# A change to a kernel

A Trainium2 kernel in raw Bass. Each change is traced through the code before it is run; then its result is given, and at the end why.

## The inputs

From the reference program:

~~~python
kernel_name = 'mk_gnn_preln_d4_gnn_r16_82a6d6'
~~~

The reference program's inputs, by name, type and shape:

~~~text
x: float32 [6250, 256]
src: int32 [106250]
dst: int32 [106250]
edge_attr_10: float32 [106250, 10]
edge_attr_4: float32 [106250, 4]
edge_weight: float32 [106250]
node_vec1: float32 [6250, 1]
L0_gnn_W_li0: float32 [64, 64]
L0_gnn_W_li1: float32 [64, 64]
L0_gnn_W_lm0: float32 [64, 64]
L0_gnn_W_lm1: float32 [64, 64]
L0_gnn_W_mlp1: float32 [10, 100]
L0_gnn_W_mlp2: float32 [100, 256]
L0_gnn_W_lo0: float32 [128, 64]
L0_gnn_W_lo1: float32 [128, 64]
L1_gnn_W: float32 [4, 256, 64]
L1_gnn_att: float32 [4, 128]
L2_gnn_w_nbr: float32 [256, 256]
L2_gnn_w_own: float32 [256, 256]
L2_gnn_bias: float32 [256]
L3_gnn_Wq: float32 [256, 256]
L3_gnn_bq: float32 [256]
L3_gnn_Wk: float32 [256, 256]
L3_gnn_bk: float32 [256]
L3_gnn_Wv: float32 [256, 256]
L3_gnn_bv: float32 [256]
L3_gnn_Wo: float32 [256, 256]
L3_gnn_bo: float32 [256]
L3_gnn_W1: float32 [256, 512]
L3_gnn_b1: float32 [512]
L3_gnn_W2: float32 [512, 256]
L3_gnn_b2: float32 [256]
L3_gnn_bn1_g: float32 [256]
L3_gnn_bn1_b: float32 [256]
L3_gnn_bn2_g: float32 [256]
L3_gnn_bn2_b: float32 [256]
~~~

## The kernel

This version passes the check below. Parts that the changes do not touch are left out, as marked.

~~~python
import math
import numpy as np
N = 6250
D = 256
E = 106250
P = 128
NT = 2 * math.ceil(N / P / 2)
NP = NT * P
FULL, REST = N // P, N % P
ET = math.ceil(E / P)
EPAD = ET * P
U, U2 = 8, 16
# ... lines 13 to 19 left out
MUL = 64
NBAS, NHID = 10, 100
# ... lines 22 to 24 left out
def build(nc, a, out):
# ... lines 26 to 32 left out
    ds = bass.ds
    def dram(name, shape, dt=F32):
        return nc.dram_tensor(name, shape, dt).ap()
    stages = []
    class Stage(ExitStack):
# ... lines 38 to 42 left out
        def sb(self, name, shape, dt=F32):
            return self.enter_context(nc.sbuf_tensor(name + self.tag, list(shape), dt))
# ... lines 45 to 51 left out
        def sem(self, name):
            handle = nc.alloc_semaphore(name + self.tag)
            self.sems.append(handle)
            return handle
        def __exit__(self, *exc):
            if self.sems and exc[0] is None:
# ... lines 58 to 60 left out
    def chain(eng, sem, base=0):
# ... lines 62 to 66 left out
        return link
    dst_pad, src_pad, w_pad = dram("dst_pad", [EPAD], I32), dram("src_pad", [EPAD], I32), dram("w_pad", [EPAD])
    a4_pad, a10_pad = dram("a4_pad", [EPAD * 4]), dram("a10_pad", [EPAD * NBAS])
# ... lines 70 to 76 stand in the diff
    rel_rows = dram("step_rel", [KP, P], BF16)
    turned3 = dram("turned3", [2, P, NP])
    base0, x1, x3 = dram("base0", [NP, D]), dram("x1", [NP, D]), dram("x3", [NP, D])
    top = Stage()
    with top:
# ... lines 82 to 92 left out
        rstd, shift = top.sb("rstd", [P, NT]), top.sb("shift", [P, NT])
# ... lines 94 to 135 left out
        def adder(dve, acc, pM, R, s_m, s_acc, node):
            def do(k, j):
# ... lines 138 to 140 left out
                nc.vector.tensor_tensor(at, at, pM[j % R][:, :], ALU.add).then_inc(s_acc, 1)
            return do
        def edge_attention(H, tab, whole, W, node_sc, slope, zero_to, loops):
# ... lines 144 to 148 left out
            with Stage() as se:
                G = se.sb("G", [P, 2 * C, W])
                pS = se.enter_context(nc.psum_tensor("pS" + se.tag, [P, SLOTS * 512], F32))
# ... lines 152 to 175 left out
                s_R, s_f, s_bt, s_al, s_msg, s_m, s_out, s_rs, s_v, s_z, s_rows = (
                    se.sem(n) for n in ("s_R", "s_f", "s_bt", "s_al", "s_msg", "s_m", "s_out", "s_rs", "s_v", "s_z", "s_rows"))
# ... lines 178 to 198 left out
                with nc.Block() as block:
# ... lines 200 to 235 left out
                    def _(dve):
# ... lines 237 to 330 left out
                        def rescale(b_):
# ... lines 332 to 335 left out
                            row = pS[:, ds(at[0], 1), 0:W]
# ... lines 337 to 386 left out
                    def _(act):
                        def copied(b_, j):
# ... lines 389 to 391 left out
                            nc.scalar.activation(tile(whole, to[j]), sum_of(of[j]), ACT.Copy).then_inc(s_out, 1)
# ... lines 393 to 395 left out
                        to, of = {}, {}
# ... lines 397 to 502 left out
        def edge_sum(u, rows, acc, hT, srcT, w_own, bias):
            with Stage() as se:
                G = se.sb("G", [P, RING, D])
                stepT = se.sb("stepT", [1, 2, KP], I32)
                R = 4
                one = [se.sb(f"one{j}", [P, P]) for j in range(R)]
                pM = [se.ps(f"pM{j}", [P, D]) for j in range(R)]
                pO = [se.ps(f"pO{j}", [P, D]) for j in range(2)]
                w_sb, b_sb = se.sb("w_sb", [P, 2, D]), se.sb("b_sb", [1, D])
                s_w, s_o = se.sem("s_w"), se.sem("s_o")
# ... lines 513 to 521 left out
                with nc.Block() as block:
# ... lines 523 to 529 left out
                    def _(dve):
# ... lines 531 to 535 left out
                        def add(k, j):
# ... lines 537 to 539 left out
                            nc.vector.tensor_tensor(at, at, pM[j % R][:, :], ALU.add).then_inc(s_acc, 1)
                            n = own_at(k)
                            if n is not None:
                                dve.wait_ge(s_o, n + 1)
                                dve.wait_ge(s_acc, added(k))
                                nc.vector.tensor_tensor(acc[:, n, :], acc[:, n, :], pO[n % 2][:, :], ALU.add).then_inc(s_acc, 1)
                        steps(dve, u, (AHEAD, load), (0, mark), (LAG, add))
                    @block.sync
                    def _(sp):
                        sp.dma_start(w_sb[:, :, :], w_own.rearrange("(c p) n -> p c n", p=P)).then_inc(s_w, 16)
                        sp.dma_start(b_sb[:, :], bias.rearrange("(a n) -> a n", a=1)).then_inc(s_w, 16)
# ... lines 551 to 555 left out
                    def _(pe):
                        pe.wait_ge(s_w, 32)
# ... lines 558 to 565 left out
                        def scatter(k, j):
# ... lines 567 to 573 left out
                            nc.tensor.matmul(pM[j % R][:, :], one[j % R][:, :], tile(G, slot[j]), start=True, stop=True).then_inc(s_m, 1)
                            n = own_at(k)
                            if n is not None:
                                freed(pe, s_acc, added(EVERY * (n - 1) - 1) + 1 if n >= 2 else 0)
                                nc.tensor.matmul(pO[n % 2][:, :], ones[0:1, :], b_sb[0:1, :], start=True, stop=False)
                                for c in range(2):
                                    ins = nc.tensor.matmul(pO[n % 2][:, :], hT[:, n, c * P:(c + 1) * P], w_sb[:, c, :], start=False, stop=(c == 1))
# ... lines 581 to 585 left out
            link(nc.vector.tensor_scalar(t, t, -0.5, 1.5, ALU.mult, ALU.add))
            link(nc.vector.tensor_tensor(r, r, t, ALU.mult))
        def tile(t, n):
# ... lines 589 to 595 stand in the diff
                yT = [st.sb(f"yT{j}", [P, D]) for j in range(NY)]
# ... lines 597 to 603 stand in the diff
                row = [st.sb(f"row{j}", [P, RW]) for j in range(2)]
                aux = [st.sb(f"aux{j}", [P, D]) for j in range(2)]
                s_w, s_y, s_t, s_yt, s_o, s_ae, s_de = (st.sem(n) for n in ("s_w", "s_y", "s_t", "s_yt", "s_o", "s_ae", "s_de"))
# ... lines 607 to 610 left out
                if beside is not None:
                    beside.begin(st)
                loads = []
                n_st = len(store)
                AH = 8 if beside is None else 12
                def turned_rows(n, j):
                    return yT[n % NY][:, :] if keep is None else tile(keep, n)
                with nc.Block() as block:
                    @block.sync
                    def _(sp):
# ... lines 621 to 623 left out
                        for dst, src in load(w_sb, b_sb):
                            loads.append(sp.dma_start(dst, src).then_inc(s_w, 16))
                        def out_rows(n, j):
                            for m in (0, 1) if n == 0 else (n + 1,):
                                if spill is not None and m < NT:
                                    sp.wait_ge(s_yt, m + 1)
                                    sp.dma_start(spill[:, :, m * P:(m + 1) * P].rearrange("c p e -> p c e"),
                                                 yT[m % NY][:, :].rearrange("p (c e) -> p c e", c=2)).then_inc(s_spill[m % NY], 16)
# ... lines 632 to 634 left out
                            for dst, src in store:
                                sp.dma_start(dst(n), src(row[j], aux[j])).then_inc(s_st[j], 16)
# ... lines 637 to 655 left out
                    def _(pool):
                        link = chain(pool, s_ln)
                        link(pool.memset(expo[:, :], -0.5))
                        def scales(g):
# ... lines 660 to 674 left out
                            pool.tensor_tensor(shift[:, at], mean[:, at], rstd[:, at], ALU.mult).then_inc(s_sh, 1)
                        for n in range(NT + GT):
                            if finish is not None and n < NT:
                                finish.second(pool, n)
                            if n >= GT and n % GT == 0:
                                scales(n // GT - 1)
                                if beside is not None:
                                    beside.rest(pool, n // GT - 2)
                    @block.scalar
                    def _(act):
                        if saved is not None:
                            act.dma_start(*saved).then_inc(s_sv, 16)
                        def norm(n, j):
                            if beside is not None:
                                beside.copies(act, n)
# ... lines 690 to 697 stand in the diff
                        def end(n, j):
                            act.wait_ge(s_o, n + 1)
                            freed(act, s_st[j], 8 * n_st * (n - j))
                            act_end(act, n, j, pO[j], row[j], aux[j]).then_inc(s_ae, 1)
                        for n in range(-AH - 6, NT + 2):
                            if finish is not None:
                                finish.scalar(act, n + AH + 6)
                            if 0 <= n < NT:
                                norm(n, n % 2)
                            if turn_on_act and 0 <= n - 1 < NT:
# ... lines 708 to 711 left out
                    def _(dve):
                        def statistics(n):
                            if finish is not None:
                                finish.ready(dve, n)
                            nc.vector.bn_stats(bn[:, n, :], tile(x_sb, n)).then_inc(s_bn, 1)
                        def turned(n, j):
# ... lines 718 to 722 left out
                            nc.vector.tensor_copy(turned_rows(n, j), pT[j][:, :]).then_inc(s_yt, 1)
                        def end(n, j):
                            dve.wait_ge(s_o, n + 1)
                            freed(dve, s_st[j], 8 * n_st * (n - j))
                            dve_end(dve, n, j, pO[j], row[j], aux[j], s_ae, b_sb).then_inc(s_de, 1)
                        if finish is not None:
                            finish.prepare(dve)
                        for n in range(-AH - 4, NT + 2):
                            if finish is not None:
                                finish.vector(dve, n + AH)
                            if 0 <= n + AH < NT:
                                statistics(n + AH)
                            if 0 <= n < NT:
                                if beside is not None:
                                    beside.lowest(dve, n)
                                if not turn_on_act:
                                    turned(n, n % 2)
                            if 0 <= n - 2 and dve_end is not None:
# ... lines 741 to 747 stand in the diff
                            for c in range(2):
                                ins = nc.tensor.transpose(pT[j][:, c * P:(c + 1) * P], y[j][:, c * P:(c + 1) * P], ident[:, :])
                            ins.then_inc(s_t, 1)
                        def multiply(n, j):
                            pe.wait_ge(s_yt, n + 1)
# ... lines 753 to 759 stand in the diff
                            ins.then_inc(s_o, 1)
                        if finish is not None:
                            finish.weights(pe)
                        for n in range(-AH - 5, NT + 1):
                            if finish is not None:
                                finish.tensor(pe, n + AH)
                            if 0 <= n < NT:
                                turn(n, n % 2)
                            if 0 <= n - 1:
                                multiply(n - 1, (n - 1) % 2)
        with Stage() as st0:
            a4S = st0.sb("a4S", [P, 4, KP])
            attr = st0.sb("attr", [P, NT])
            sc_f = st0.sb("sc_f", [P, NT])
            sc_m = st0.sb("sc_m", [P, NT])
# ... lines 775 to 789 stand in the diff
                    frow, trow = rowA[0:1, 0:ET], rowB[0:1, 0:ET]
                    kcol, tk, nk, nkc, base = (sx.sb(n, [P, KB]) for n in ("kcol", "tk", "nk", "nkc", "base"))
                    tki, nki = sx.sb("tki", [P, KB], I32), sx.sb("nki", [P, KB], I32)
                    slot, etile = sx.sb("slot", [P, 3, KB], I32), sx.sb("etile", [P, 2, KB], I32)
                    relK, dstK = sx.sb("relK", [P, KB, P]), sx.sb("dstK", [P, KB, P])
                    recK = sx.sb("recK", [P, KB, 5, P])
                    relH = sx.sb("relH", [P, KB, P], BF16)
                    many = dstK[0:1, :, :].rearrange("a b k -> a (b k)")
                    gdst, gsrc, gw = sx.sb("gdst", [P, KB, P], I32), sx.sb("gsrc", [P, KB, P], I32), sx.sb("gw", [P, KB, P])
                    g4 = [sx.sb(f"g4_{j}", [P, 4 * P]) for j in range(2)]
                    hiO = [sx.sb(f"hiO{z}", [P, HC, HI], BF16) for z in range(2)]
                    loO = [sx.sb(f"loO{z}", [P, HC, LO], BF16) for z in range(2)]
                    digits = sx.sb("digits", [P, LO, KP // LO])
                    lanes = sx.sb("lanes", [NG, 2, LO, HI, LO])
                    nodeG, nhG = sx.sb("nodeG", [NG, 2, LO]), sx.sb("nhG", [NG, 2, LO, NT])
                    col = sx.sb("col", [P, 3, KB])
                    deg, degt = sx.sb("deg", [P, NT]), sx.sb("degt", [P, NT])
                    pB = [sx.ps(f"pB{j}", [P, 512]) for j in range(2)]
                    pT = [sx.ps(f"pT{j}", [P, 512]) for j in range(4)]
                    pC, pZ = sx.ps("pC", [P, NT]), sx.ps("pZ", [P, 512])
# ... lines 810 to 816 stand in the diff
                    s_pc, s_deg, s_sq, s_col, s_cr, s_rr, s_join, s_jc, s_out, s_rec = (
                        sx.sem(n) for n in ("s_pc", "s_deg", "s_sq", "s_col", "s_cr", "s_rr", "s_join", "s_jc", "s_out", "s_rec"))
                    s_x, s_a = sx.sem("s_x"), sx.sem("s_a")
                    def rows_of(t):
                        return t.rearrange("(t q) -> t q", t=ET)
                    with nc.Block() as block:
                        @block.sync
                        def _(sp):
# ... lines 825 to 827 left out
                            for dst, src, w in ((dst_pad, a["dst"], 1), (src_pad, a["src"], 1), (w_pad, a["edge_weight"], 1),
                                                (a4_pad, a["edge_attr_4"].rearrange("e c -> (e c)"), 4),
                                                (a10_pad, a["edge_attr_10"].rearrange("e c -> (e c)"), NBAS)):
                                sp.dma_start(dst[0:E * w].rearrange("(a b) -> a b", a=50 * w),
                                             src.rearrange("(a b) -> a b", a=50 * w)).then_inc(s_pad, 16)
                            sp.wait_ge(s_zero, 3)
                            sp.dma_start(dst_pad[E:EPAD].rearrange("(a b) -> a b", a=1), padi[0:1, 0, 0:EPAD - E]).then_inc(s_pad, 16)
                            sp.dma_start(src_pad[E:EPAD].rearrange("(a b) -> a b", a=1), padi[0:1, 1, 0:EPAD - E]).then_inc(s_pad, 16)
# ... lines 836 to 847 stand in the diff
                                sp.dma_start(attr[:, 0:FULL], vec[0:FULL * P].rearrange("(t p) -> p t", p=P)).then_inc(s_a, 16)
                                sp.dma_start(attr[0:REST, FULL:FULL + 1], vec[FULL * P:N].rearrange("(p o) -> p o", o=1)).then_inc(s_a, 16)
                            sp.wait_ge(s_nd, 3)
                            with nc.allow_non_contiguous_dma(reason="896 step entries"):
                                sp.dma_start(node_i.rearrange("(b p) -> p b", p=P), nki[:, :]).then_inc(s_ndd, 16)
                                sp.dma_start(node_f.rearrange("(b p) -> p b", p=P), nkc[:, :]).then_inc(s_ndd, 16)
                                for q in range(3):
# ... lines 855 to 865 stand in the diff
                            with nc.allow_non_contiguous_dma(reason="896 step entries"):
                                sp.dma_start(nodeG[:, :, :], node_f.rearrange("(h g s) -> g h s", h=2, s=LO)).then_inc(s_ndr, 16)
                            sp.wait_ge(s_gw, 16 * KB)
                            sp.dma_start(x_sb[:, 0:FULL, :], a["x"][0:FULL * P, :].rearrange("(t p) c -> p t c", p=P)).then_inc(s_x, 16)
                            sp.wait_ge(s_zero, 6)
                            sp.dma_start(x_sb[0:REST, FULL, :], a["x"][FULL * P:N, :]).then_inc(s_x, 16)
                            sp.wait_ge(s_rel, KB + 1)
                            sp.dma_start(rel_rows.rearrange("(b p) e -> p b e", p=P), relH[:, :, :]).then_inc(s_rec, 16)
                            sp.wait_ge(s_out, 1)
                            sp.dma_start(rec.rearrange("(b p) w e -> p b w e", p=P), recK[:, :, :, :]).then_inc(s_rec, 16)
# ... lines 876 to 882 stand in the diff
                        def _(pool):
                            pool.iota(kcol[:, :], [[P, KB]], base=0, channel_multiplier=1,
                                      allow_small_or_imprecise_dtypes=True).then_inc(s_const, 1)
# ... lines 886 to 894 left out
                            pool.wait_ge(s_tk, 1)
# ... lines 896 to 908 left out
                                                        bass.IndirectOffsetOnAxis(ap=tki[:, b:b + 1], axis=0)).then_inc(s_g10[b % 2], 16)
                        @block.vector
                        def _(dve):
# ... lines 912 to 918 stand in the diff
                            nc.vector.memset(nodeR[0:1, 0:LAG], 0)
                            link = chain(dve, s_v)
# ... lines 921 to 932 left out
                            nc.vector.tensor_copy(tki[:, :], tk[:, :]).then_inc(s_tk, 1)
# ... lines 934 to 940 left out
                            nc.vector.tensor_scalar(etile[:, 0, :], tk[:, :], 1.0, None, ALU.add).then_inc(s_nd, 1)
                            nc.vector.tensor_scalar(etile[:, 1, :], etile[:, 1, :], RING - 1, None, ALU.bitwise_and).then_inc(s_nd, 1)
                            nc.vector.tensor_copy(nki[:, :], nkc[:, :]).then_inc(s_nd, 1)
# ... lines 944 to 974 left out
                            dve.wait_ge(s_ndr, 48)
# ... lines 976 to 1023 left out
                        def _(pe):
                            pe.wait_ge(s_zero, 7)
# ... lines 1026 to 1089 left out
                        def _(act):
# ... lines 1091 to 1122 left out
                                nc.scalar.activation(lanes[:, h, :, :, :].rearrange("g s i l -> g l s i"),
                                                     pT[h][0:NG, :].rearrange("g (l s i) -> g l s i", l=LO, s=LO), ACT.Copy).then_inc(s_ln, 1)
                            act.wait_ge(s_deg, 2)
# ... lines 1126 to 1137 stand in the diff
                        self.part = [st.sb(f"part{j}", [P, 3, NBAS, P], BF16) for j in range(KB)]
                        self.s_hi, self.s_rest, self.s_mid, self.s_low, self.s_r10 = (
                            st.sem(n) for n in ("s_hi", "s_rest", "s_mid", "s_low", "s_r10"))
                    def copies(self, act, n):
                        for b in range(5) if n == 0 else [n // 2 + 4] if n in (2, 4) else []:
                            nc.scalar.activation(self.part[b][:, 0, :, :], c10[b], ACT.Copy).then_inc(self.s_hi, 1)
                        b = (n - 8) // GT
                        if n % GT == 8 % GT and 0 <= b < KB:
                            act.wait_ge(self.s_rest, b + 1)
                            nc.scalar.activation(self.part[b][:, 1, :, :], c10[b], ACT.Copy).then_inc(self.s_mid, 1)
                    def rest(self, pool, b):
                        if 0 <= b < KB:
                            pool.wait_ge(self.s_hi, b + 1)
                            pool.tensor_tensor(c10[b], c10[b], self.part[b][:, 0, :, :], ALU.subtract).then_inc(self.s_rest, 1)
                    def lowest(self, dve, n):
                        b = (n - 10) // GT
                        if n % GT == 0 and 0 <= b < KB:
                            dve.wait_ge(self.s_mid, b + 1)
                            nc.vector.tensor_tensor(self.part[b][:, 2, :, :], c10[b], self.part[b][:, 1, :, :], ALU.subtract).then_inc(self.s_low, 1)
                    def stores(self, sp, n):
                        b = (n - 13) // GT
                        if n % GT == 3 and 0 <= b < KB:
                            sp.wait_ge(self.s_low, b + 1)
# ... lines 1161 to 1171 stand in the diff
                    NQ, GS, NZ = K // 4, 8, 3
                    G = se.sb("G", [P, GS, D])
                    KW = 96
                    w1, wr = se.sb("w1", [KW, NHID]), se.sb("wr", [KW, NHID])
# ... lines 1176 to 1185 left out
                    pM = [se.ps(f"pM{j}", [P, 2 * D]) for j in range(2)]
                    pI = se.ps("pI", [P, P])
                    s_w, s_z, s_c, s_i, s_y, s_v, s_p = (se.sem(n) for n in ("s_w", "s_z", "s_c", "s_i", "s_y", "s_v", "s_p"))
# ... lines 1189 to 1192 left out
                    s_zero, s_w9 = se.sem("s_zero"), se.sem("s_w9")
# ... lines 1194 to 1202 left out
                    with nc.Block() as block:
                        @block.sync
                        def _(sp):
                            sp.wait_ge(s_w9, 1)
                            for r in range(3):
                                for i in range(3):
                                    at = 32 * r + NBAS * i
                                    sp.dma_start(w1[at:at + NBAS, :], a["L0_gnn_W_mlp1"]).then_inc(s_w, 16)
                            for q, c in enumerate((0, 1, 3, 2)):
                                sp.dma_start(w2s[:, q * MUL:(q + 1) * MUL], a["L0_gnn_W_mlp2"][:, c * MUL:(c + 1) * MUL]).then_inc(s_w, 16)
                            for q in range(NQ):
# ... lines 1214 to 1216 left out
                                for r in range(3):
                                    sp.dma_start(a10T[q % 2][32 * r:32 * r + 3 * NBAS, :, :], rec10[4 * q:4 * q + 4, :, :].rearrange("s c e -> c s e")).then_inc(s_a[q % 2], 16)
                                if q == 0:
                                    sp.wait_ge(s_zero, 1)
# ... lines 1221 to 1224 left out
                        def _(pool):
                            def two(q):
                                pool.wait_ge(s_y, 4 * q + 4)
# ... lines 1228 to 1237 left out
                        def _(act):
                            def silu(q):
                                if 0 <= q < NQ:
                                    act.wait_ge(s_h, q + 1)
                                    freed(act, s_e, 4 * q - 4)
                                    nc.scalar.activation(hid[q % 2][:, :, :], pH[:, :, :], ACT.Silu, scale=1 / math.sqrt(NBAS)).then_inc(s_hs, 1)
                            def vectors(q, s):
                                if 0 <= q < NQ:
# ... lines 1246 to 1254 left out
                                    for m in range(3):
                                        to = slice(zi + 5 + m, ti + m + 1, ti - zi - 5)
                                        ins = nc.scalar.activation(zt[:, to, :], g[:, 0:m + 2:m + 1, :], ACT.Copy, scale=a4S[:, 1 + m, k:k + 1])
                                    ins.then_inc(s_y, 1)
# ... lines 1259 to 1266 left out
                        def _(dve):
                            nc.vector.memset(w1[:, :], 0.0).then_inc(s_w9, 1)
                            for j in range(2):
                                nc.vector.memset(a10T[j][:, :, :], 0.0).then_inc(s_w9, 1)
                            nc.vector.memset(zero[:, :], 0.0).then_inc(s_zero, 1)
                            nc.vector.memset(acc[:, 0:2 * CLEAR, :], 0.0).then_inc(s_z, 1)
                            nc.vector.tensor_copy(pI[:, :], iota[:, :]).then_inc(s_i, 1)
                            dve.wait_ge(s_w, 16 * 13)
# ... lines 1275 to 1292 left out
                            def dots(q):
                                if 0 <= q < NQ:
                                    dve.wait_ge(s_two, q + 1)
                                    z, t = z_of(q), t_of(q)
                                    nc.vector.tensor_tensor(z[:, :, 4, :], z[:, :, 4, :], t[:, :, 2, :], ALU.add).then_inc(s_v, 1)
                            def three(q, b, w):
                                if 0 <= q < NQ:
                                    dve.wait_ge(s_e, 4 * q + 4)
                                    dve.wait_ge(s_y, 4 * q + 4)
                                    z = z_of(q)[:, :, b:b + 3, :]
                                    nc.vector.tensor_tensor(z, pE[q % 2][:, :, w, :].unsqueeze(2).broadcast_to([P, 4, 3, MUL]), z, ALU.mult)
                            def pair(q):
                                if 0 <= q < NQ:
                                    dve.wait_ge(s_v, q + 1)
                                    z = z_of(q)[:, :, 0:5:4, :]
                                    nc.vector.tensor_tensor(z, pE[q % 2][:, :, 0:2, :], z, ALU.mult).then_inc(s_p, 1)
                            def add(q, s):
                                k = 4 * q + s
                                if 0 <= q < NQ:
# ... lines 1312 to 1320 left out
                                    to = tile(acc, at[k % 16])
                                    nc.vector.tensor_tensor(to, to, pM[k % 2][:, :], ALU.add).then_inc(s_acc, 1)
# ... lines 1323 to 1334 left out
                        def _(pe):
                            pe.wait_ge(s_w, 16 * 13)
# ... lines 1337 to 1348 left out
                            def scatter(q, s):
                                if 0 <= q < NQ:
# ... lines 1351 to 1355 left out
                                    nc.tensor.matmul(pM[k % 2][:, :], one[q % 2][:, s, :], z_of(q)[:, s, :, :], start=True, stop=True).then_inc(s_m, 1)
# ... lines 1357 to 1363 left out
                x_sb = acc[:, :, 0:D]
                class Layer0End:
                    R = 20
                    def begin(self, st):
                        self.wo = st.sb("wo", [P, 2, MUL])
                        self.w, self.wp, self.att = st.sb("w1", [P, 2, D + 2 * H1]), st.sb("wp", [P, 2, D]), st.sb("att", [P, H1, 2 * F1])
# ... lines 1370 to 1374 left out
                        self.s_wo, self.s_w1, self.s_ms, self.s_t, self.s_mt, self.s_o, self.s_x, self.s_c, self.s_x1 = (
                            st.sem(n) for n in ("s_wo", "s_w1", "s_ms", "s_t0", "s_mt", "s_o0", "s_x", "s_c", "s_x1"))
                    def load(self, sp, n):
                        if n == 0:
                            sp.dma_start(self.wo[:, 0, :], a["L0_gnn_W_lo0"]).then_inc(self.s_wo, 16)
                            sp.dma_start(self.wo[0:MUL, 1, :], a["L0_gnn_W_lo1"][MUL:2 * MUL, :]).then_inc(self.s_wo, 16)
                            sp.dma_start(self.wo[MUL:P, 1, :], a["L0_gnn_W_lo1"][0:MUL, :]).then_inc(self.s_wo, 16)
                        if n == 4:
                            for h in range(H1):
                                sp.dma_start(self.w[:, :, h * F1:(h + 1) * F1], a["L1_gnn_W"][h].rearrange("(c p) f -> p c f", p=P)).then_inc(self.s_w1, 16)
                            sp.dma_start(self.att[:, :, :].rearrange("p h f -> p (h f)"),
                                         a["L1_gnn_att"].rearrange("(a h) f -> a (h f)", a=1).broadcast_to([P, H1 * 2 * F1])).then_inc(self.s_w1, 16)
                        freed(sp, self.s_x, n - self.R + 1)
                        sp.dma_start(self.bs[n % self.R][:, :], base0[n * P:(n + 1) * P, :]).then_inc(self.s_b[n % self.R], 16)
# ... lines 1389 to 1395 left out
                    def scalar(self, act, n):
                        if 0 <= n < NT:
                            freed(act, self.s_t, n - 1)
                            nc.scalar.activation(self.ms[n % 2][:, :, :].rearrange("p (c h) k -> p h c k", h=2),
                                                 tile(acc, n).rearrange("p (h c k) -> p h c k", h=2, k=MUL), ACT.Copy,
                                                 scale=sc_o[:, ds(n, 1)]).then_inc(self.s_ms, 1)
# ... lines 1402 to 1413 left out
                    def vector(self, dve, m):
# ... lines 1415 to 1422 left out
                        if 0 <= n < NT:
                            dve.wait_ge(self.s_o, n + 1)
                            dve.wait_ge(self.s_b[n % self.R], n // self.R * 16 + 16)
                            bs, pO, to = self.bs[n % self.R], self.pO[n % 2], tile(x_sb, n)
# ... lines 1427 to 1455 left out
                def act_end(act, n, j, pO, row, aux):
# ... lines 1457 to 1461 left out
        with Stage() as s12:
            whole = s12.sb("acc1", [P, NT + 1, D + H1])
            acc = whole[:, 1:NT + 1, :]
            x_sb = acc[:, :, 0:D]
# ... lines 1466 to 1527 left out
            def act_end(act, n, j, pO, row, aux):
                return nc.scalar.activation(row[:, :], pO[0][:, :], ACT.Copy)
            with Stage() as st2:
                hT, srcT = st2.sb("hT2", [P, NT, D]), st2.sb("srcT", [P, ET], I32)
                node_stage(2, x_sb, rstd, shift, [D],
                           lambda w, b: [(w[0][:, :, :], a["L2_gnn_w_nbr"].rearrange("(c p) n -> p c n", p=P))],
                           [0], act_end, None, [(lambda n: table[2][ds(n * P, P), :], lambda row, aux: row[:, :])], keep=hT, finish=Layer1End(),
                           turn_on_act=True)
                edge_sum(U2, table[2], x_sb, hT, srcT, a["L2_gnn_w_own"], a["L2_gnn_bias"])
            F3 = D // H3
            with Stage() as st:
                qk = [st.sb(f"qk{j}", [P, 2 * D]) for j in range(2)]
                s_l = st.sem("s_l")
                def act_end(act, n, j, pO, row, aux):
                    act.wait_ge(s_l, 3 * n + 3)
                    return nc.scalar.activation(tile(score3, n), row[:, D:D + H3], ACT.Copy)
                def dve_end(dve, n, j, pO, row, aux, s_ae, b):
# ... lines 1545 to 1554 left out
                node_stage(3, x_sb, rstd, shift, [2 * D, D], qkv, [2 * D, D], act_end, dve_end,
                           [(lambda n: table[3][ds(n * P, P), :], lambda row, aux: row[:, :])], RW=D + H3,
                           saved=(x3.rearrange("(t p) c -> p t c", p=P), x_sb), spill=turned3)
        with Stage() as st3:
# ... lines 1559 to 1563 left out
            WIDE = GN * P
            LAST = N - (NG - 1) * WIDE
            FB = 2 * D // P
            accT = st3.sb("accT", [P, 2, NU * P])
            w1, w2, b1 = st3.sb("w1", [P, 2, 2 * D]), st3.sb("w2", [P, FB, D]), st3.sb("b1", [P, FB])
# ... lines 1569 to 1571 left out
            scale, offset = st3.sb("scale", [P, 2]), st3.sb("offset", [P, 2])
# ... lines 1573 to 1610 left out
            with Stage() as st:
# ... lines 1612 to 1615 left out
                vT, yT = [st.sb(f"vT{j}", [P, 2, WIDE]) for j in range(2)], [st.sb(f"yT{j}", [P, 2, WIDE]) for j in range(2)]
                norm = BatchNorm(st)
                pT = [st.ps(f"pT{j}", [P, 2, P]) for j in range(2)]
                pO = [[st.ps(f"pO{j}_{c}", [P, WIDE]) for c in range(2)] for j in range(2)]
                s_w, s_b, s_c, s_at, s_t, s_tc, s_o, s_e, s_l, s_ff = (
                    st.sem(n) for n in ("s_w", "s_b", "s_c", "s_at", "s_t", "s_tc", "s_o", "s_e", "s_l", "s_ff"))
                s_v = [st.sem(f"s_v{j}") for j in range(4)]
                s_y = [st.sem(f"s_y{j}") for j in range(2)]
# ... lines 1624 to 1626 left out
                with nc.Block() as block:
# ... lines 1628 to 1649 left out
                    def _(dve):
# ... lines 1651 to 1657 left out
                        wide = lambda t, n: t[:, n, :].unsqueeze(2).broadcast_to([P, H3, F3])
# ... lines 1659 to 1704 left out
                    def _(pe):
# ... lines 1706 to 1711 left out
                        def multiply(g):
                            if g == 0:
                                pe.wait_ge(s_w, 16)
                            pe.wait_ge(s_tc, min(GN * g + GN, NU))
                            pe.wait_ge(s_y[g % 2], g // 2 * 16 + 16)
                            freed(pe, s_e, 2 * (g - 1))
                            for c in range(2):
                                to = pO[g % 2][c][:, 0:size(g)]
                                nc.tensor.matmul(to, ident[:, :], yT[g % 2][:, c, 0:size(g)], start=True, stop=False)
                                for k in range(2):
                                    ins = nc.tensor.matmul(to, wo[:, k, c * P:(c + 1) * P], vT[g % 2][:, k, 0:size(g)], start=False, stop=(k == 1))
                                ins.then_inc(s_o, 1)
# ... lines 1724 to 1731 left out
            x_sb = acc[:, :, 0:D]
            with Stage() as st:
                h1 = [st.sb(f"h1_{j}", [P, 2, WIDE]) for j in range(3)]
                fT = [st.sb(f"fT{j}", [P, FB, WIDE]) for j in range(2)]
                norm = BatchNorm(st)
                pF = [st.ps(f"pF{q}", [P, WIDE]) for q in range(FB)]
                pO = [[st.ps(f"pO{j}_{c}", [P, WIDE]) for c in range(2)] for j in range(2)]
# ... lines 1739 to 1800 left out
            with Stage() as st:
# ... lines 1802 to 1804 left out
                with nc.Block() as block:
                    @block.scalar
                    def _(act):
                        for g in range(NG):
                            for c in range(2):
                                freed(act, s_t, GN * (g - 2))
                                nc.scalar.activation(zT[g % 3][:, c, 0:size(g)], accT[:, c, group(g)], ACT.Identity,
                                                     bias=offset[:, c:c + 1], scale=scale[:, c:c + 1]).then_inc(s_z, 1)
# ... lines 1813 to 1850 left out
~~~

## The check

Each version is built for the chip and then run in the instruction-level simulator with its race detector on. The run must end, and the outputs must be finite and agree with the reference within bounds. A version can fail by a data race, a semaphore race, a deadlock, NaN or inf, wrong values, a read of memory that it has not written, or a refusal by the build. The simulator fills memory that was never written with NaN and refuses most reads of bytes that still belong to an earlier tile. The race detector takes semaphore waits and drains, with what follows from them, as order. Queue order serves between TensorE's matmuls and transposes, except in the row-tile case below; on another engine it does not order a compute instruction's write after an earlier compute instruction's read, whatever the distance. It also counts as data races, when nothing orders them, two engines on one PSUM bank and 32-partition quadrant, reads included; two matmuls from different row tiles of one tiling mode into one bank and quadrant; and two Pool instructions in which different Q7 cores both read or both write the same 16 partitions, the cores being counted from each operand's start partition. A wait on an engine's compute instruction covers its earlier compute instructions. Most reads of SBUF or PSUM bytes last written under another tensor's name are refused, padding included.

## Change 1, to the kernel above

~~~diff
--- before.py
+++ after.py
@@ -70,7 +70,6 @@
     node_i, node_f = dram("step_node_i", [KP], I32), dram("step_node_f", [KP])
     node_s = dram("step_slots", [3, KP], I32)
     node_t = dram("step_tiles", [2, KP], I32)
-    wbig = dram("wbig", [D, 2 * D])
     table = [dram(f"table{n}", [NP, w]) for n, w in enumerate((D, D + H1, D, D + H3))]
     rec, rows = dram("step_rec", [KP, 5, P]), dram("step_rows", [4, KP + 1])
     rec10 = dram("step_a10", [KP, 3 * NBAS, P], BF16)
@@ -589,7 +588,7 @@
             return t[:, ds(n, 1), :].rearrange("p a c -> p (a c)")
         GT = 5
         def node_stage(layer, x_sb, rstd, shift, wide, load, biases, act_end, dve_end, store, RW=D, keep=None,
-                       finish=None, saved=None, beside=None, turn_on_act=False, spill=None):
+                       finish=None, saved=None, beside=None, turn_on_act=False, spill=None, blocks=None):
             with Stage() as st:
                 y = [st.sb(f"y{j}", [P, D]) for j in range(2)]
                 NY = 2 if spill is None else 4
@@ -597,7 +596,7 @@
                 s_spill = [st.sem(f"s_spill{j}") for j in range(NY)]
                 if finish is not None:
                     finish.begin(st)
-                w_sb = [st.sb(f"w_sb{q}", [P, 2, w]) for q, w in enumerate(wide)] if finish is None or finish.w is None else [finish.w]
+                w_sb = [st.sb(f"w_sb{q}", [P, 2, w]) for q, w in enumerate(wide if blocks is None else ())] if finish is None or finish.w is None else [finish.w]
                 b_sb = [st.sb(f"b_sb{q}", [P, w]) if w else None for q, w in enumerate(biases)]
                 pT = [st.ps(f"pT{j}", [P, D]) for j in range(2)]
                 pO = [[st.ps(f"pO{j}_{q}", [P, w]) for q, w in enumerate(wide)] for j in range(2)]
@@ -690,8 +689,11 @@
                             if n % GT == 0:
                                 act.wait_ge(s_sh, n // GT + 1)
                             freed(act, s_t, n - 1)
-                            nc.scalar.activation(y[j][:, :], tile(x_sb, n), ACT.Relu, bias=shift[:, ds(n, 1)],
-                                                 scale=rstd[:, ds(n, 1)]).then_inc(s_y, 1)
+                            if blocks is not None:
+                                ins = blocks.norm(y[j], tile(x_sb, n), n)
+                            else:
+                                ins = nc.scalar.activation(y[j][:, :], tile(x_sb, n), ACT.Relu, bias=shift[:, ds(n, 1)], scale=rstd[:, ds(n, 1)])
+                            ins.then_inc(s_y, 1)
                         def turned(n, j):
                             act.wait_ge(s_t, n + 1)
                             nc.scalar.activation(turned_rows(n, j), pT[j][:, :], ACT.Copy).then_inc(s_yt, 1)
@@ -741,7 +743,8 @@
                                 end(n - 2, n % 2)
                     @block.tensor
                     def _(pe):
-                        pe.wait_ge(s_w, 16 * len(loads))
+                        if loads:
+                            pe.wait_ge(s_w, 16 * len(loads))
                         def turn(n, j):
                             pe.wait_ge(s_y, n + 1)
                             freed(pe, s_yt, n - 1)
@@ -753,7 +756,9 @@
                             freed(pe, s_ae, n - 1)
                             if dve_end is not None:
                                 freed(pe, s_de, n - 1)
-                            for q, w in enumerate(wide):
+                            if blocks is not None:
+                                ins = blocks.multiply(pO[j][0], turned_rows(n, j))
+                            for q, w in enumerate(wide if blocks is None else ()):
                                 for c in range(2):
                                     ins = nc.tensor.matmul(pO[j][q][:, :], turned_rows(n, j)[:, c * P:(c + 1) * P], w_sb[q][:, c, :],
                                                            start=(c == 0), stop=(c == 1))
@@ -775,15 +780,15 @@
             sc_o = st0.sb("sc_o", [P, NT])
             with Stage() as st:
                 x_sb = st.sb("x_in", [P, NT, D])
+                w0 = st.sb("w0", [P, 2, 2, P])
                 g10 = [st.sb(f"g10_{j}", [P, NBAS * P]) for j in range(2)]
                 turned_of = lambda t: t[:, :].rearrange("k (e c) -> k c e", c=NBAS)
                 c10 = [st.sb(f"c10_{j}", [P, NBAS, P])[:, :, :] for j in range(KB - 2)] + [turned_of(g10[b % 2]) for b in (KB - 2, KB - 1)]
                 with Stage() as sx:
                     FT, HC, HI, LO = E // P, P // 2, 32, 4
                     NG = KP // LO // 2
-                    zf = sx.sb("zf", [P, 2 * D])
+                    zf = sx.sb("zf", [NBAS, P])
                     padi = sx.sb("padi", [1, 2, P], I32)
-                    gt = sx.sb("gt", [MUL, 2, 3, 3 * MUL])
                     first = sx.sb("first", [1, ET], I32)
                     rowA, rowB, hit = (sx.sb(n, [P if n == "hit" else 1, KP + 1]) for n in ("rowA", "rowB", "hit"))
                     join = sx.sb("join", [1, KP + 1])
@@ -810,7 +815,7 @@
                     HALF = (ET - 1) // 2
                     outK, gsf, hiF, loF, below = recK[:, :, 1, :], recK[:, :, 3, :], recK[:, :, 0, :], recK[:, :, 4, :], recK[:, :, 2, :]
                     s_const, s_zero, s_pad, s_first, s_row, s_ts = (sx.sem(n) for n in ("s_const", "s_zero", "s_pad", "s_first", "s_row", "s_ts"))
-                    s_v, s_tk, s_nd, s_ndd, s_ndr, s_w1, s_w2 = (sx.sem(n) for n in ("s_v", "s_tk", "s_nd", "s_ndd", "s_ndr", "s_w1", "s_w2"))
+                    s_v, s_tk, s_nd, s_ndd, s_ndr, s_w1 = (sx.sem(n) for n in ("s_v", "s_tk", "s_nd", "s_ndd", "s_ndr", "s_w1"))
                     s_gd, s_gs, s_gw, s_p10, s_tr, s_cp = (sx.sem(n) for n in ("s_gd", "s_gs", "s_gw", "s_p10", "s_tr", "s_cp"))
                     s_g4, s_g10 = ([sx.sem(f"{n}{j}") for j in range(2)] for n in ("s_g4", "s_g10"))
                     s_rel, s_src, s_oh, s_ch, s_ev, s_dt, s_ln, s_nh = (sx.sem(n) for n in ("s_rel", "s_src", "s_oh", "s_ch", "s_ev", "s_dt", "s_ln", "s_nh"))
@@ -836,12 +841,11 @@
                             sp.dma_start(w_pad[E:EPAD].rearrange("(a b) -> a b", a=1), zf[0:1, 0:EPAD - E]).then_inc(s_pad, 16)
                             sp.dma_start(a4_pad[4 * E:4 * EPAD].rearrange("(a b) -> a b", a=4), zf[0:4, 0:EPAD - E]).then_inc(s_pad, 16)
                             sp.dma_start(a10_pad[NBAS * E:NBAS * EPAD].rearrange("(a b) -> a b", a=NBAS), zf[0:NBAS, 0:EPAD - E]).then_inc(s_pad, 16)
-                            for r in range(2):
-                                sp.dma_start(wbig[r * P:(r + 1) * P, :], zf[:, :]).then_inc(s_w1, 16)
                             sp.wait_ge(s_zero, 4)
-                            for f, w1 in enumerate(("L0_gnn_W_li1", "L0_gnn_W_lm1")):
-                                for m in range(3):
-                                    sp.dma_start(gt[:, f, m, m * MUL:(m + 1) * MUL], a[w1]).then_inc(s_w1, 16)
+                            for f, (first_of, other) in enumerate((("L0_gnn_W_li0", "L0_gnn_W_li1"), ("L0_gnn_W_lm0", "L0_gnn_W_lm1"))):
+                                for c, half, name in ((0, 0, first_of), (0, 1, other), (1, 0, other), (1, 1, other)):
+                                    at = slice(half * MUL, half * MUL + MUL)
+                                    sp.dma_start(w0[at, c, f, at], a[name]).then_inc(s_w1, 16)
                             sp.wait_ge(s_zero, 5)
                             vec = a["node_vec1"].rearrange("n o -> (n o)")
                             with nc.allow_non_contiguous_dma(reason="6250 attributes, node on partition"):
@@ -855,11 +859,6 @@
                                     sp.dma_start(node_s[q, :].rearrange("(b p) -> p b", p=P), slot[:, q, :]).then_inc(s_ndd, 16)
                                 for q in range(2):
                                     sp.dma_start(node_t[q, :].rearrange("(b p) -> p b", p=P), etile[:, q, :]).then_inc(s_ndd, 16)
-                            sp.wait_ge(s_w1, 128)
-                            for f, w0 in enumerate(("L0_gnn_W_li0", "L0_gnn_W_lm0")):
-                                sp.dma_start(wbig[0:MUL, f * D:f * D + MUL], a[w0]).then_inc(s_w2, 16)
-                                sp.dma_start(wbig[MUL:D, f * D + MUL:(f + 1) * D].rearrange("(u m) c -> u m c", m=3),
-                                             gt[:, f, :, :]).then_inc(s_w2, 16)
                             sp.wait_ge(s_ndd, 112)
                             sp.dma_start(nodeR[0:1, LAG:KP + LAG], node_i.rearrange("(a k) -> a k", a=1)).then_inc(s_ndr, 16)
                             sp.dma_start(nodeA[0:1, :], node_i.rearrange("(a k) -> a k", a=1)).then_inc(s_ndr, 16)
@@ -876,7 +875,7 @@
                             for r, row in enumerate((join, rowA, rowB, hit)):
                                 sp.dma_start(rows[r:r + 1, :], row[0:1, :]).then_inc(s_rec, 16)
                             sp.wait_ge(s_rec, 96)
-                            sp.wait_ge(s_w2, 64)
+                            sp.wait_ge(s_w1, 128)
                             sp.wait_ge(s_x, 32)
                             sp.wait_ge(s_ndr, 48)
                         @block.gpsimd
@@ -912,7 +911,7 @@
                             nc.vector.memset(zf[:, :], 0.0).then_inc(s_zero, 1)
                             nc.vector.memset(padi[0:1, 0, :], NOWHERE).then_inc(s_zero, 1)
                             nc.vector.memset(padi[0:1, 1, :], 0).then_inc(s_zero, 1)
-                            nc.vector.memset(gt[:, :, :, :], 0.0).then_inc(s_zero, 1)
+                            nc.vector.memset(w0[:, :, :, :], 0.0).then_inc(s_zero, 1)
                             nc.vector.memset(attr[:, :], 0.0).then_inc(s_zero, 1)
                             nc.vector.memset(x_sb[:, FULL:NT, :], 0.0).then_inc(s_zero, 1)
                             nc.vector.memset(ones[:, :], 1.0).then_inc(s_zero, 1)
@@ -1126,12 +1125,24 @@
                             nc.scalar.activation(dis[:, :], deg[:, :], ACT.Sqrt).then_inc(s_sq, 1)
                 def act_end(act, n, j, pO, row, aux):
                     return nc.scalar.activation(row[:, :], pO[0][:, 0:D], ACT.Copy, scale=sc_f[:, ds(n, 1)])
+                class Blocks:
+                    def norm(self, y, xt, n):
+                        scaled = dict(bias=shift[:, ds(n, 1)], scale=rstd[:, ds(n, 1)])
+                        nc.scalar.activation(y[:, 0:MUL], xt[:, 0:MUL], ACT.Relu, **scaled)
+                        return nc.scalar.activation(y[:, MUL:D].rearrange("p (m k) -> p k m", m=3),
+                                                    xt[:, MUL:D].rearrange("p (k m) -> p k m", m=3), ACT.Relu, **scaled)
+                    def multiply(self, pO, yT):
+                        to = pO.rearrange("p (f b k) -> p f b k", f=2, b=4)
+                        for c in range(2):
+                            ins = nc.tensor.matmul(to[:, :, 2 * c:2 * c + 2, :], yT[:, c * P:(c + 1) * P], w0[:, c, :, :], start=True, stop=True)
+                        return ins
                 def dve_end(dve, n, j, pO, row, aux, s_ae, b):
                     xt = tile(x_sb, n)
-                    nc.vector.scalar_tensor_tensor(aux[:, 0:MUL], pO[1][:, 0:MUL], sc_m[:, ds(n, 1)], xt[:, 0:MUL],
+                    pM = pO[0][:, D:2 * D]
+                    nc.vector.scalar_tensor_tensor(aux[:, 0:MUL], pM[:, 0:MUL], sc_m[:, ds(n, 1)], xt[:, 0:MUL],
                                                    ALU.mult, ALU.add)
                     return nc.vector.scalar_tensor_tensor(
-                        aux[:, MUL:D].rearrange("p (k m) -> p m k", m=3), pO[1][:, MUL:D].rearrange("p (m k) -> p m k", m=3),
+                        aux[:, MUL:D].rearrange("p (k m) -> p m k", m=3), pM[:, MUL:D].rearrange("p (m k) -> p m k", m=3),
                         sc_m[:, ds(n, 1)], xt[:, MUL:D].rearrange("p (k m) -> p m k", m=3), ALU.mult, ALU.add)
                 class Parts:
                     def begin(self, st):
@@ -1161,11 +1172,10 @@
                             sp.dma_start(rec10[b * P:(b + 1) * P, :, :], self.part[b][:, :, :, :].rearrange("k i c e -> k (i c) e")).then_inc(self.s_r10, 16)
                     def stored(self, sp):
                         sp.wait_ge(self.s_r10, 16 * KB)
-                node_stage(0, x_sb, rstd, shift, [D, D],
-                           lambda w, b: [(w[q][:, :, :], wbig[:, q * D:(q + 1) * D].rearrange("(c p) n -> p c n", p=P)) for q in range(2)],
-                           [0, 0], act_end, dve_end,
+                node_stage(0, x_sb, rstd, shift, [2 * D], lambda w, b: [],
+                           [0], act_end, dve_end,
                            [(lambda n: table[0][ds(n * P, P), :], lambda row, aux: row[:, :]),
-                            (lambda n: base0[ds(n * P, P), :], lambda row, aux: aux[:, :])], beside=Parts())
+                            (lambda n: base0[ds(n * P, P), :], lambda row, aux: aux[:, :])], beside=Parts(), blocks=Blocks())
             with Stage() as st:
                 acc = st.sb("acc0", [P, NT, 2 * D])
                 with Stage() as se:
~~~

### Trace

1. The hunks, in order.
- DRAM `wbig` is removed.
- `node_stage` gains `blocks=None`.
- `w_sb` is empty when `blocks` is set.
- ScalarE `norm` calls `blocks.norm`; `s_y` moves to the returned instruction.
- `pe.wait_ge(s_w, ...)` is skipped when `loads` is empty.
- TensorE `multiply` calls `blocks.multiply(pO[j][0], ...)`; `s_o` sits on its last matmul.
- New SBUF `w0` [P, 2, 2, P] in the outer `st`.
- `zf` shrinks to [NBAS, P]; `gt` is removed.
- Semaphore `s_w2` is removed.
- Eight DMAs fill `w0` on `s_w1`, in place of the `wbig` zeroing and the `gt` loads.
- `sp.wait_ge(s_w1, 128)` and the four `wbig` DMAs are removed from the middle of the sync queue.
- The closing `s_w2 >= 64` wait becomes `s_w1 >= 128`.
- The fourth memset now clears `w0`.
- Class `Blocks` is added; `dve_end` reads `pO[0][:, D:2 * D]` instead of `pO[1]`.
- The layer 0 call passes `wide=[2 * D]`, no loads, `biases=[0]`, `blocks=Blocks()`.

2. `zf`. The reads are `zf[0:1, 0:EPAD - E]`, `zf[0:4, ...]` and `zf[0:NBAS, ...]`. ET = ceil(106250/128) = 831, EPAD = 106368, EPAD - E = 118. The largest read is 10 partitions by 118 columns, inside [10, 128]. `memset(zf[:, :], 0.0)` writes all of it, and `sp.wait_ge(s_zero, 3)` precedes the reads. Other readers of `zf` in omitted lines cannot be checked.

3. `w0` writers. The memset is the fourth increment of `s_zero`, and `sp.wait_ge(s_zero, 4)` precedes the DMAs. The destinations are `w0[at, c, f, at]` for (c, half) = (0,0), (0,1), (1,0), (1,1) and f = 0, 1. These are eight disjoint 64×64 blocks, matching the [MUL, MUL] shape the weights had in the old DMAs. 8 × 16 = 128 agrees with the closing `sp.wait_ge(s_w1, 128)`. The off-diagonal blocks hold the memset's zeros, so every byte the matmul reads is written under the name `w0`.

4. Is `w0` ordered before TensorE reads it, with the `s_w` wait gone? The sync queue waits for 128 before its block ends. The passage into the next block rests on `Stage.__exit__` and the block end, which are omitted. `x_sb` crosses the same boundary by `sp.wait_ge(s_x, 32)`. This point stays open on unseen lines and carries no finding.

5. The removed mid-queue `s_w1` wait ordered only the `wbig` and `gt` DMAs, and both tensors are gone. `sp.wait_ge(s_ndd, 112)` still guards the loads that follow.

6. `Blocks.norm`. The two activations write `y[:, 0:64]` and `y[:, 64:256]`, which are disjoint. `freed(act, s_t, n - 1)` precedes both. `s_y` is incremented by the second, and by the stated rule a wait on an engine's compute instruction covers its earlier compute instructions, so `pe.wait_ge(s_y, n + 1)` covers both. Input column 64 + 3k + m lands at column 64 + 64m + k.

7. Values. After the transposes, chunk c = 0 holds the scalars on partitions 0–63 and m = 0 on 64–127. Chunk 1 holds m = 1 and m = 2. `w0[:, 0, f, :]` is diag(W0, W1) and `w0[:, 1, f, :]` is diag(W1, W1). Output `to[:, f, 2c:2c+2, :]` puts blocks [scalar, m0, m1, m2] at columns 256f + 64b. The old `wbig` row 64 + 3u + m carried `gt[u, f, m, :]`, nonzero at columns m·64, which gives the same "(m k)" output. The layout agrees with `pM[:, MUL:D].rearrange("p (m k) -> p m k", m=3)`.

8. Written-bits. Both matmuls use `start=True, stop=True` in one bank. The Trainium skill, "PSUM — Partial Sum Buffer", states that a first matmul clears the bits over the bank but leaves the data. c = 0 writes columns 0–127 and 256–383; c = 1 writes 128–255 and 384–511. Nothing accumulates, so the first result survives. Each matmul has 256 output columns within one 2 KiB bank. Whether the builder accepts the split output pattern, or `rearrange` on `pO[j][0]`, is not shown by the printed lines.

9. PSUM layout. `pO = [[st.ps(..., [P, w]) for q, w in enumerate(wide)] for j in range(2)]`. Before, with `wide = [D, D]`, ScalarE read tensor `pO[j][0]` and VectorE read tensor `pO[j][1]`. The allocator `ps` is omitted. Now `pO[j][0]` is [128, 512] fp32, 2048 bytes per partition. That is one bank, which step 8 requires since each matmul spans columns on both halves. `act_end` reads `pO[0][:, 0:D]` and `dve_end` reads `pO[0][:, D:2 * D]`, both on all 128 partitions.

10. Are those two reads ordered? ScalarE `end`: `act.wait_ge(s_o, n + 1)`, `freed(act, s_st[j], 8 * n_st * (n - j))`, then the activation, which increments `s_ae`. VectorE `end`: `dve.wait_ge(s_o, n + 1)`, the same `freed`, then `dve_end`. Layer 0's `dve_end` receives `s_ae` but its body is printed in full and has no wait on it.
- n = 0: both wait for `s_o >= 1`, the store count is 0, and both are released by the same matmul.
- n = 25, j = 1: `s_o >= 26`, `s_st[1] >= 16·24 = 384`, which covers the stores of the odd tiles up to tile 23 only.
- n = 49: `s_o >= 50`, `s_st[1] >= 768`, which covers tile 47.

11. Is there an indirect order? VectorE runs `end(n - 2)` in trip n after `statistics(n + 12)`, `beside.lowest` and `turned(n)`. The waits in `turned` are omitted; its data is `pT[j]` from transpose n, which follows `s_y >= n + 1`, that is ScalarE's `norm(n)`. On TensorE, `turn(n)` follows `multiply(n - 2)`, which waits `s_ae >= n - 3`, the ends up to tile n - 4. The tail of the ScalarE loop (lines 708 to 711) is omitted. The range runs to NT + 2 and `norm` comes first in the body, which points to `end(n - 2)` after `norm(n)`. Then `norm(n)` does not cover ScalarE's `end(n - 2)`.

12. The last trips do not depend on that placement for tile 49. In trip 51 VectorE has no `turned` call; its latest link to ScalarE is `turned(49)`, through `norm(49)`. ScalarE's `end(49)` waits on `s_o >= 50`, which follows `norm(49)`, so it comes later than that link. In the other direction, ScalarE waits on `s_yt` only through TensorE, and VectorE's `end(49)` comes after `turned(49)`. Neither read of `pO[1][0]` for tile 49 is ordered against the other.

13. The Trainium skill, "PSUM — Partial Sum Buffer", states that two engines on one bank and quadrant collide, read against read and on disjoint columns included. The check counts this as a data race. Layer 3 also uses a [P, 2D] tensor, but its `act_end` waits on `s_l` and reads `row`, not PSUM.

14. Reuse of `pO[j]`: `freed(pe, s_ae, n - 1)` and `freed(pe, s_de, n - 1)` hold `multiply(n)` until both readers of tile n - 2 finish, which orders the write after the reads.

15. Weighing. Values, semaphore counts and initialisation close. A build refusal over the split output pattern or an empty load list is possible but unsupported by the printed lines. The unordered ScalarE and VectorE reads of one PSUM bank have no wait between them on any schedule, likely from tile 0 and surely at tile 49. The forecast is a data race by PSUM bank conflict.

Verdict before the run: it fails with a data race (chance of passing: 6 in 100).

### Result

The version failed with a data race.

~~~text
PsumBankConflict: PSUM bank conflict (core 0): DVE READ(pO0_0_5) and the earlier Activation READ(pO0_0_5) both use PSUM bank 2, partitions 0-31, and nothing orders them: the earlier instruction is Activation instruction #98 and engine DVE is only synchronized with Activation instructions through #97.
Prior Instruction I-1583 : ACT Activation wait:S[s_o_5]>=1 out=[dt.float32@row0_5_set:[[256, 128], [1, 256]]] in=[dt.float32@pO0_0_5_set:[[512, 128], [1, 256]], 0, dt.float32@sc_f_2_set:[[50, 128], [1, 1]], 0] func=ActivationFunctionType.Copy  update:S[s_ae_5]++1
Current Instruction I-1920 : DVE TensorScalarPtr wait:S[s_o_5]>=1 out=[dt.float32@aux0_5_set:[[256, 128], [1, 64]]] in=[dt.float32@pO0_0_5_set+256:[[512, 128], [1, 64]], dt.float32@sc_m_2_set:[[50, 128], [1, 1]], dt.float32@x_in_3_set:[[12800, 128], [1, 64]]] op0=AluOpType.mult reverse0=False op1=AluOpType.add reverse1=False apply_transpose=False is_tensor_scalar_addr=False is_scalar_tensor_tensor=True is_tensor_tensor_scan=False negate_second_output=False 
~~~

## Trying a fix

Steps 10 to 13 found it: I-1583, Activation #98, reads `pO0_0_5` for tile 0, I-1920 on DVE reads the same bank 2, and both wait only for `s_o_5` >= 1, DVE's view ending at #97. The repair makes `dve_end` wait for that tile's `s_ae`.

~~~diff
--- before.py
+++ after.py
@@ -1139,4 +1139,5 @@
                 def dve_end(dve, n, j, pO, row, aux, s_ae, b):
                     xt = tile(x_sb, n)
+                    dve.wait_ge(s_ae, n + 1)
                     pM = pO[0][:, D:2 * D]
                     nc.vector.scalar_tensor_tensor(aux[:, 0:MUL], pM[:, 0:MUL], sc_m[:, ds(n, 1)], xt[:, 0:MUL],
~~~

`s_ae` rises once per tile, on ScalarE's PSUM read itself, so n + 1 puts both VectorE reads behind it. `multiply` already waits for `s_de` before the bank is rewritten. A cycle looks unlikely: ScalarE's end of tile n needs stores of tile n - 2, and statistics run 12 tiles ahead. Left-out lines, or a value fault that the early stop hid, are the remaining risk; a pass is likely. Chance of passing: 88 in 100.

The patched version passed the check.

The pass confirms that tile-wise waiting on `s_ae` orders the two reads, that no deadlock follows, and that the merged matmuls give right values; the patched version was not run on a chip. It cures the fault by ordering the two reads of each tile, and the whole change stays.

## Why change 1 failed

The rule comes from the check and from the Trainium skill, "PSUM — Partial Sum Buffer": two engines on one bank and quadrant collide, read against read and on disjoint columns included. By that page a chip is harmed too when the reads overlap, with status 1004 and mostly wrong data (not run on a chip). Before the change VectorE read a separate tensor, `pO[1]`, likely in another bank; the allocator `ps` is not printed.

The trace in hindsight. Steps 9 and 10 decided it: one bank, two readers, both released by `s_o >= 1` at tile 0. One statement in step 12 is false, though its conclusion stands. VectorE's latest link to ScalarE at tile 49 is not `norm(49)`: its wait `s_o >= 50` follows `multiply(49)`, which waits for `s_ae >= 48`, so it reaches ScalarE's `end(47)`, which comes after `norm(49)` in the order that step 11 inferred. That is still earlier than `end(49)`, so the two reads remain unordered. The counts hold: 118 padding columns, 128 on `s_w1`, 384 and 768 on `s_st[1]`.

Step 11 inferred ScalarE's order from left-out lines; at tile 0 the message likewise finds no order between the two reads. Step 12's tile 49 case was not reached in the failing run. The doubts of steps 8 and 15 are settled: the patched version keeps the split output and the empty load list, and it passed. Step 4 rested on left-out lines; the patched version differs in none of those lines and cleared the check.

To carry over. When a change merges two PSUM tensors into one that fits a single bank, list the engines that read or write each part and, where two of them share a 32-partition quadrant, look for an order between their accesses, by one wait or by a chain of waits. A shared wait on the producing matmul does not order ScalarE against VectorE, and disjoint columns do not help.
